# A change to a kernel

A Trainium2 kernel in raw Bass. Each change is traced through the code before it is run; then its result is given, and at the end why.

## The inputs

From the reference program:

~~~python
kernel_name = 'mk_xattn_ffn_d1_seqx_r8_f3c8b1'
~~~

The reference program's inputs, by name, type and shape:

~~~text
x: float32 [64, 64, 256]
ctx_2048: float32 [64, 64, 256]
L0_xattn_Wq: float32 [64, 64]
L0_xattn_bq: float32 [64]
L0_xattn_Wk: float32 [64, 64]
L0_xattn_bk: float32 [64]
L0_xattn_Wv: float32 [64, 64]
L0_xattn_bv: float32 [64]
L0_xattn_Wo: float32 [64, 64]
L0_xattn_bo: float32 [64]
L0_ffn_Wr: float32 [16, 256]
L0_ffn_bias: float32 [16]
L0_ffn_Wg: float32 [16, 256, 128]
L0_ffn_Wu: float32 [16, 256, 128]
L0_ffn_Wd: float32 [16, 128, 256]
L0_ffn_sWg: float32 [256, 128]
L0_ffn_sWu: float32 [256, 128]
L0_ffn_sWd: float32 [128, 256]
~~~

## The kernel

This version passes the check below. Parts that the changes do not touch are left out, as marked.

~~~python
# ... lines 1 to 3 stand in the diff
ALU = mybir.AluOpType
ACT = mybir.ActivationFunctionType
AX = mybir.AxisListType
F32 = mybir.dt.float32
BF16 = mybir.dt.bfloat16
I32 = mybir.dt.int32
class Step:
    def __init__(self, r, i=None, turn=4):
        self.r, self.i, self.turn = r, i, turn
    def batch(self, off=0):
        return self.r + off if self.i is None else self.turn * self.i + (self.r + off)
    def pair(self, off=0):
        h = (self.r + off) // 2
        return h if self.i is None else self.turn // 2 * self.i + h
    def mod(self, n, off=0):
        return (self.r + off) % n
    def odd_pair(self, off=0):
        return (self.r + off) // 2 % 2
# ... lines 22 to 24 left out
    def pairs(self, off, per=1, add=0):
        v = per * ((self.r + off) // 2) + add
        return v if self.i is None else (self.turn // 2 * per) * self.i + v
    def turns(self, off, n, per, add=0):
        v = per * ((self.r + off) // n) + add
        return v if self.i is None else (self.turn // n * per) * self.i + v
    def has(self, off, n=64):
        return self.i is not None or 0 <= self.r + off < n
def wait(eng, sem, value, most=None):
    if isinstance(value, int):
        if most is not None:
            value = min(value, most)
        if value <= 0:
            return
    eng.wait_ge(sem, value)
def xattn_moe(nc, x, ctx_in, w6, bias6, rope, ident_in, w_router, b_router, w_gu, w_down,
              shared_gu, shared_down, counts, below, out):
    NB, C, T = 64, 64, 256
    P = 128
    H, D = 8, 8
    ORDER = (0, 2, 4, 6, 1, 3, 5, 7)
    NP = NB // 2
    PARTS = 3
# ... lines 48 to 50 left out
    EPS = 1e-5
    E, I = 16, 128
    TT = NP
    NS = 80
    ROW = T + 4
    BIG = 1024.0
    REGION = 4224
# ... lines 58 to 65 stand in the diff
    scratch = nc.dram_tensor("parts", (NB, SLOTS, C, T), BF16, kind="Internal").ap()
    with ExitStack() as stack:
# ... lines 68 to 71 left out
        def sem(name):
            return stack.enter_context(nc.semaphore(name))
        X = sb("X", [P, NP, T])
# ... lines 75 to 77 left out
        bias = sb("bias", [P, 6])
# ... lines 79 to 103 left out
        O = sb("O", [P, T])
# ... lines 105 to 108 left out
        mv2 = sb("mv2", [P, 2, 2])
        vv = sb("vv", [P, 2, 4])
        newton = sb("newton", [P, 3])
        ring = sb("ring", [P, RING, ROW])
        xT_all = sb("xT_all", [P, TT, 2, P])
        xTs = [xn[:, i].rearrange("p (c n) -> p c n", c=2) for i in range(2)]
        blank = sb("blank", [P, ROW])[:]
# ... lines 116 to 118 left out
        late = parts_sb[:].bitcast(F32)
        sgu = late[:, 0:512].rearrange("p (c i) -> p c i", c=2)
        sd = late[:, 512:768]
        cnt = sb("cnt", [P, E + TT + NS + E * E])
        low = sb("low", [P, 2, P])
        br = sb("br", [P, E])
        LG = sb("LG", [P, TT * E])
        route_sb = sb("route_sb", [P, 8, W])
        GE, PA, PB, OH0, OH1, MM = [route_sb[:, i] for i in range(6)]
        CU = [route_sb[:, 6 + i] for i in range(2)]
        ix = sb("ix", [P, 2, GROUP])[:]
        m1 = sb("m1", [P, 2, TT])[:]
        slot = sb("slot", [P, 2, TT], I32)
        small = sb("small", [P, 12, E])
        base, total, n_f, end, le, per, ones = [small[:, i] for i in range(7)]
        n_i, fill_at = small[:, 7].bitcast(I32), small[:, 8].bitcast(I32)
# ... lines 135 to 137 left out
        owner, first_row = table[:, 0], table[:, 1]
# ... lines 139 to 143 left out
        sg = work[:, 0:2].rearrange("p a b t -> p a (b t)")
        aT = [work[:, 2 + i].rearrange("p b t -> p (b t)") for i in range(2)]
# ... lines 146 to 153 left out
        bank_a = psum("bank_a")
        bank_b = psum("bank_b")
        tile_bank = (bank_a, bank_b)
        up_bank, mid_bank, down_bank = bank_st, (bank_o, bank_s[2]), bank_s[0:2]
        taken = [((n - 11) % 16 % 3, 1)[(n - 11) % 16 == 15] for n in range(2 * H)]
        S_BANK = (taken[:H], taken[H:])
# ... lines 160 to 203 left out
        s_x2 = sem("s_x2")
# ... lines 205 to 212 stand in the diff
        s_wx = sem("s_wx")
        s_wr = sem("s_wr")
        s_blank = sem("s_blank")
# ... lines 216 to 221 stand in the diff
        s_lge = sem("s_lge")
        s_pos = sem("s_pos")
        s_ex = sem("s_ex")
        s_rt = sem("s_rt")
        s_first = sem("s_first")
        s_fill_at = sem("s_fill_at")
# ... lines 228 to 234 left out
        s_sg = sem("s_sg")
        s_ssi = sem("s_ssi")
        s_sa = sem("s_sa")
        s_sd = sem("s_sd")
        s_sx = sem("s_sx")
# ... lines 240 to 243 left out
        s_a = sem("s_a")
        s_h = sem("s_h")
        s_he = sem("s_he")
        s_d = sem("s_d")
        s_ye = sem("s_ye")
        s_comb = sem("s_comb")
        s_hs = sem("s_hs")
        s_second = sem("s_second")
# ... lines 252 to 257 left out
        DRAIN = 64
        LOOP = None
        def steps(eng, step, first=FIRST, loop=LOOP, last=LAST, turn=4):
# ... lines 261 to 269 left out
        def implied(eng, at, sem_, value):
            if at.i is None:
                wait(eng, sem_, value)
        PAD = 64
# ... lines 274 to 280 stand in the diff
        @block.sync
        def _(sp):
            def load_x(g):
                sp.dma_start(X[:, 4 * g:4 * g + 4, :],
# ... lines 285 to 326 left out
            def step(at):
# ... lines 328 to 366 left out
                if at.has(5):
# ... lines 368 to 370 left out
                    dst = scratch.rearrange("(n b) s c t -> n b c s t", b=2)
                    for half in range(2):
                        to = dst[bass.ds(pair, 1), half:half + 1].rearrange("n b c s t -> (n b c) s t")
                        own = parts[C * half:C * half + C, at.odd_pair(5), qk_]
                        sp.dma_start(to[:, PARTS * qk_:PARTS * qk_ + PARTS], own).then_inc(s_ptw[n], 16)
                        if qk_:
# ... lines 377 to 396 stand in the diff
            sp.wait_ge(s_PV, 2 * NB)
# ... lines 398 to 404 stand in the diff
                    g, m = known(at.batch(3)), at.mod(4, 3)
                    for k in range(2):
                        sp.dma_start(pair_in[:, m, k], res[:, bass.ds(g, 1), k]
# ... lines 408 to 418 left out
        def _(pool):
# ... lines 420 to 426 left out
            nc.gpsimd.memset(blank, 0.0).then_inc(s_blank, 1)
            pool.wait_ge(s_blank, 1)
            nc.gpsimd.iota(blank[:, T:T + 1].bitcast(mybir.dt.int32), pattern=[[0, 1]], base=2 * TT * P,
                           channel_multiplier=1).then_inc(s_blank, 1)
            pool.wait_ge(s_blank, 2)
# ... lines 432 to 474 stand in the diff
                    wait(pool, s_rope, at.value(1, 7))
# ... lines 476 to 483 left out
                if at.has(2):
# ... lines 485 to 490 left out
                    nc.gpsimd.tensor_tensor(Mb[:, c, 1, :], M[:, c, :], Mb[:, c, 0, :],
                                            ALU.subtract).then_inc(s_msp, 1)
                if at.has(6):
                    p, h = at.odd_pair(6), at.mod(2)
                    wait(pool, s_p2, at.value(1, 7))
                    nc.gpsimd.tensor_tensor(parts[:, p, h, 2, :], rest[:, h], parts[:, p, h, 1, :],
# ... lines 497 to 504 stand in the diff
                        pool.compute_val(at.value(1, -3))
                    apart(pool)
                    wait(pool, s_ye, at.value(1, -3))
                    pool.indirect_dma_start(
# ... lines 509 to 511 left out
                        bounds_check=2 * TT * P - 1, oob_is_err=False).then_inc(s_put[at.mod(8, -4)], 16)
            steps(pool, put, 0, (8, 80), NS + 4, 8)
        @block.scalar
# ... lines 515 to 520 stand in the diff
                    for i in range(1, 4):
                        nc.scalar.activation(Qf[i][PAD:P], Qf[0][PAD:P], ACT.Copy).then_inc(s_padc, 1)
                        nc.scalar.activation(Kf[i][PAD:P], Kf[0][PAD:P], ACT.Copy).then_inc(s_padc, 1)
# ... lines 524 to 526 left out
                for k in range(H):
# ... lines 528 to 532 left out
                    if k == 1 and at.r % 2 == 0 and at.has(6):
                        p, pair = at.odd_pair(6), at.pair(6)
                        act.wait_ge(s_rstd1, 1 if at.i is None and pair < 4 else 2)
                        wait(act, s_proj, at.value(1, 3))
                        apart(act)
                        nc.scalar.activation(xn[:, p, :], X[:, bass.ds(pair, 1), :].rearrange("p a t -> p (a t)"),
                                             ACT.Identity, scale=rstd1[:, bass.ds(pair, 1)],
# ... lines 540 to 550 stand in the diff
                        wait(act, s_mr[m], at.turns(1, 2, 16))
                        nc.scalar.activation(Mt[:, m, :], bank_a[:].bitcast(BF16)[0:4 * H, 0:P], ACT.Copy).then_inc(s_tme, 1)
# ... lines 553 to 562 left out
                    if k == 7 and at.r % 2 == 0 and at.has(-2):
                        wait(act, s_BT, at.pairs(-2, add=1))
                        wait(act, s_WO, at.pairs(-2))
                        nc.scalar.activation(OT[:], bank_b[:, 0:T], ACT.Copy).then_inc(s_BTe, 1)
                    if k == 0 and at.r % 2 == 0 and at.has(-6):
                        wait(act, s_xt, at.pairs(-6, add=1))
# ... lines 569 to 578 stand in the diff
            nc.scalar.activation(prob[:, 0, :], prob[:, 1, :], ACT.Exp).then_inc(s_ex, 1)
            def tile(at, n, base):
                if at.has(0, n):
                    implied(act, at, s_g, at.value(1, base - 1))
                    wait(act, s_t, at.value(1, base + 1))
                    nc.scalar.activation(xTs[at.mod(2)][:], tile_bank[at.mod(2)][:, 0:2 * P]
# ... lines 585 to 607 stand in the diff
            def stats(first, end):
                for p in range(first, end + 1):
                    if p < end:
# ... lines 611 to 617 left out
            def scales(first, end):
# ... lines 619 to 621 left out
                nc.vector.scalar_tensor_tensor(shift1[:, first:end], mv1[:, first:end, 0], -1.0,
                                               rstd1[:, first:end], ALU.mult, ALU.mult).then_inc(s_rstd1, 1)
            stats(0, 4)
            dve.wait_ge(s_w, 48)
            nc.vector.tensor_copy(ident_b[:], ident[:]).then_inc(s_bo, 1)
# ... lines 627 to 633 stand in the diff
                dve.wait_ge(s_rt, done[0])
            def by_expert(t):
# ... lines 636 to 642 stand in the diff
                nc.vector.tensor_scalar(base, cnt[:, 0:E], 1024.0, float(REGION), ALU.add, ALU.mult).then_inc(s_const, 1)
                dve.wait_ge(s_const, 3)
# ... lines 645 to 703 stand in the diff
                if n == 3:
                    op = nc.vector.tensor_copy(n_f, n_i)
                if n == 4:
                    nc.vector.tensor_scalar(per, n_f, -float(P), float(REGION), ALU.mult, ALU.add)
                    op = nc.vector.tensor_tensor_scan(end, ones, n_f, 0.0, ALU.mult, ALU.add)
                if n == 5:
                    op = nc.vector.tensor_scalar(le, end, tile_no[:, 1:2], None, ALU.is_le)
                if n == 6:
                    nc.vector.tensor_reduce(tab_f[:, 2:3], le, AX.X, ALU.add)
                    op = nc.vector.tensor_tensor(per, per, le, ALU.mult)
                if n == 7:
                    nc.vector.tensor_scalar(tab_f[:, 0:1], tab_f[:, 2:3], float(E - 1), None, ALU.min)
                    op = nc.vector.tensor_reduce(tab_f[:, 3:4], per, AX.X, ALU.add)
                if n == 8:
                    op = nc.vector.scalar_tensor_tensor(tab_f[:, 1:2], tile_no[:, 1:2], float(P), tab_f[:, 3:4],
                                                        ALU.mult, ALU.add)
# ... lines 720 to 725 stand in the diff
                    if at.r % 2 == 1 and at.has(-3) and k == 3:
                        wait(dve, s_x2, at.pairs(-3, add=1))
                    if at.r % 2 == 1 and at.has(-3) and k == 4:
                        wait(dve, s_st2, at.pairs(-3, add=1))
# ... lines 730 to 737 left out
                    if k == 2 and at.r % 2 == 1 and at.has(-3):
                        pair = at.pair(-3)
# ... lines 740 to 743 left out
                    if k == 3 and at.r % 2 == 1 and at.has(-3):
                        nc.vector.bn_stats(st2[:], X[:, bass.ds(at.pair(-3), 1), :]
# ... lines 746 to 766 stand in the diff
                            constants()
                        wait(dve, s_lg, at.pairs(-6, add=1))
# ... lines 769 to 779 left out
                    if k == 5 and at.has(-1):
# ... lines 781 to 787 left out
                        half = at.mod(2, -1)
                        if half == 0:
                            wait(dve, s_BT, at.pairs(-1, add=-1))
                        nc.vector.tensor_tensor(
                            On[at.odd_pair(-1)][:, :, C * half:C * half + C]
                            .rearrange("p a (j g e) -> p a j g e", g=2, e=D), o[:, :, :, :, 0:D],
                            rden[:].rearrange("p (a j g o) -> p a j g o", a=2, g=2, o=1)
# ... lines 795 to 823 stand in the diff
                        nc.vector.tensor_tensor(by_expert(Lm), by_expert(LG), over_experts(m1[:, 0, :]),
                                                ALU.subtract).then_inc(s_ex, 1)
                if at.i is None and at.r in rest_of_pairs:
# ... lines 827 to 853 left out
            nc.vector.tensor_tensor(gate[:, 0, :], prob[:, 3, :], prob[:, 0, :], ALU.mult)
            then(nc.vector.tensor_tensor(gate[:, 1, :], prob[:, 1, :], prob[:, 0, :], ALU.mult))
# ... lines 856 to 861 stand in the diff
                    for n in range(4):
                        last = nc.vector.scalar_tensor_tensor(
                            (half_sum[4 * (g % 2) + n], X[:, 4 * g + n, :])[k], pair_in[:, g % 4, k, n, :],
# ... lines 865 to 872 stand in the diff
            pe.wait_ge(s_w, 48)
            nc.tensor.matmul(bank_a[:, 0:1], w[:, 5, :], bias[:, 5:6], start=True, stop=True).then_inc(s_bo, 1)
# ... lines 875 to 878 left out
            def readers(at, bank):
                even = at.r % 2 == 0
                if bank is bank_a:
                    return ((s_tme, at.value(1, 1), NB), (s_On, at.value(1, -1), NB),
                            (s_Ve, at.pairs(0 if even else 1, add=1), NP))
                last, norm = (-4, -8) if even else (-3, -7)
# ... lines 885 to 890 stand in the diff
                if group == 0:
                    wait(pe, s_Ve, at.pairs(0, add=1))
                    wait(pe, s_Oe, at.value(1, 0))
                b = at.mod(2, off)
                for chunk in range(2):
                    for j in range(4):
                        first = 32 * (H * (2 * chunk + b) + 2 * j + group) - (D + 1) * group
# ... lines 898 to 902 left out
            def step(at):
                even = at.r % 2 == 0
                for k in range(H):
# ... lines 906 to 944 left out
                    if even and k == 2 and at.has(-6):
# ... lines 946 to 948 left out
                        for c in range(2):
                            last = nc.tensor.matmul(bank_b[:, 0:E], xT_all[:, at.pair(-6), c, :], wr[:, c, :],
                                                    start=(c == 0), stop=(c == 1))
                        last.then_inc(s_lg, 1)
# ... lines 953 to 959 stand in the diff
                                            ident_b[:]).then_inc(s_TM, 1)
# ... lines 961 to 988 left out
                    if not even and k == 7 and at.has(-5):
                        wait(pe, s_xs, at.pairs(-5, add=1))
                        held(at, bank_b, (s_rope, at.value(1, 7), NB))
                        if at.i is None:
                            wait(pe, s_x2, at.pairs(-3, add=1), NP)
                        for c in range(2):
# ... lines 995 to 1011 stand in the diff
                                                    start=True, stop=True)
                        last.then_inc(s_tabt, 1)
                    n = shared_tile(at, k)
                    if n == 0:
# ... lines 1016 to 1035 stand in the diff
            pe.wait_ge(s_owner, 1)
            def tile(at, n, base, load, gate_up, down):
                if at.has(0, n):
# ... lines 1039 to 1041 left out
                    for c in range(2):
                        last = nc.tensor.transpose(tile_bank[at.mod(2)][:, P * c:P * c + P],
                                                   rows_[:, P * c:P * c + P], ident[:])
                    last.then_inc(s_t, 1)
                if at.has(-1, n):
# ... lines 1047 to 1053 stand in the diff
                        last = nc.tensor.matmul(up_bank[m][:, 0:2 * I], xTs[m][:, c, :], weights(c),
                                                start=(c == 0), stop=(c == 1))
                    last.then_inc(s_g, 1)
                if at.has(-2, n):
                    m = at.mod(2, -2)
                    implied(pe, at, s_he, at.value(1, base - 3))
                    wait(pe, s_a, at.value(1, base - 1))
                    nc.tensor.transpose(mid_bank[m][:, 0:P], ar[m][:], ident[:]).then_inc(s_h, 1)
# ... lines 1062 to 1068 stand in the diff
                    weights = down(at)
                    nc.tensor.matmul(down_bank[m][:, 0:T], aT[m][:, 0:P], weights,
                                     start=True, stop=True).then_inc(s_d, 1)
# ... lines 1072 to 1086 left out
            def expert_of(at, off):
                e = nc.values_load(owner[0:1, bass.ds(at.batch(off), 1)], engines=[mybir.EngineType.PE],
                                   min_val=0, max_val=E - 1,
                                   skip_runtime_bounds_check_because="a count of experts, at most E - 1 by its minimum")
# ... lines 1091 to 1096 stand in the diff
    from concourse.bass_utils import run_bass_kernel_spmd as run
    H, D, T = 8, 8, 256
# ... lines 1099 to 1117 left out
    E, P = 16, 128
# ... lines 1119 to 1133 left out
~~~

## The check

Each version is built for the chip and then run in the instruction-level simulator with its race detector on. The run must end, and the outputs must be finite and agree with the reference within bounds. A version can fail by a data race, a semaphore race, a deadlock, NaN or inf, wrong values, a read of memory that it has not written, or a refusal by the build. The simulator fills memory that was never written with NaN and refuses most reads of bytes that still belong to an earlier tile. The race detector takes semaphore waits and drains, with what follows from them, as order. Queue order serves between TensorE's matmuls and transposes, except in the row-tile case below; on another engine it does not order a compute instruction's write after an earlier compute instruction's read, whatever the distance. It also counts as data races, when nothing orders them, two engines on one PSUM bank and 32-partition quadrant, reads included; two matmuls from different row tiles of one tiling mode into one bank and quadrant; and two Pool instructions in which different Q7 cores both read or both write the same 16 partitions, the cores being counted from each operand's start partition. A wait on an engine's compute instruction covers its earlier compute instructions. Most reads of SBUF or PSUM bytes last written under another tensor's name are refused, padding included.

## Change 1, to the kernel above

~~~diff
--- before.py
+++ after.py
@@ -1,3 +1,4 @@
+import itertools
 from contextlib import ExitStack
 import concourse.bass as bass
 from concourse import mybir
@@ -58,8 +59,19 @@
     BLANK = E * REGION
     RING = 12
     GROUP = 4
+    SIZES = (4,) * 7 + (2, 2)
+    GROUPS = len(SIZES)
     W = GROUP * E
-    ROUTE = 20
+    def first_of(g):
+        return sum(SIZES[:g])
+    def ranked(g, ops):
+        return 1 + sum(16 + n for n in SIZES[:g]) + ops
+    def placed(g, k):
+        return ranked(g, 12 + SIZES[g] + 2 * k + 2)
+    EARLY = 18
+    SPOTS = ((64, 3), (64, 5), (64, 7), (65, 3), (65, 6), (66, 3), (68, 1), (68, 4), (68, 6), (69, 1), (69, 4),
+             (69, 6), (70, 0), (70, 2), (70, 4), (70, 6), (71, 0), (71, 2), (71, 4), (71, 6), (72, 0))
+    LATE_COPY = 28
     slots = nc.dram_tensor("slots", (BLANK + P, ROW), F32, kind="Internal").ap()
     results = nc.dram_tensor("results", (2 * TT * P, T), F32, kind="Internal").ap()
     SLOTS = PARTS + 2 * PARTS - 1
@@ -205,8 +217,6 @@
         s_st2 = sem("s_st2")
         s_guess = sem("s_guess")
         s_nw = sem("s_nw")
-        s_vv = sem("s_vv")
-        s_sh2 = sem("s_sh2")
         s_mv2 = sem("s_mv2")
         s_bo = sem("s_bo")
         s_beff = sem("s_beff")
@@ -216,6 +226,7 @@
         s_fill = sem("s_fill")
         s_id = sem("s_id")
         s_xs = sem("s_xs")
+        s_xc = sem("s_xc")
         s_xt = sem("s_xt")
         s_xte = sem("s_xte")
         s_lg = sem("s_lg")
@@ -274,7 +285,12 @@
         MINUS = -1.0058441162109375
         Qf, Kf = [q.bitcast(F32) for q in Q], [k.bitcast(F32) for k in K]
         def shared_tile(at, k):
-            return 4 * (at.r - DRAIN) + k // 2 if at.r >= DRAIN and k % 2 == 1 else -1
+            return SPOTS.index((at.r, k)) if (at.r, k) in SPOTS else -1
+        def fill_rows(half, engine):
+            _, rows = nc.values_load_multi_w_load_instructions(
+                fill_at[0:1, E // 2 * half:E // 2 * (half + 1)], engines=[engine], min_val=0, max_val=BLANK - P,
+                skip_runtime_bounds_check_because="a region's first row and a count of at most 4096")
+            return rows
         def apart(eng):
             eng.wait_ge(s_w, 48)
         block = stack.enter_context(nc.Block())
@@ -377,20 +393,20 @@
                             sp.dma_start(to[:, 2 * PARTS:SLOTS], own[:, 0:PARTS - 1, :]).then_inc(s_ptw[n], 16)
             steps(sp, step)
             sp.wait_ge(s_fill_at, 1)
-            for e in range(E):
-                row = nc.values_load(fill_at[0:1, e:e + 1], engines=[mybir.EngineType.SP],
-                                     min_val=0, max_val=BLANK - P,
-                                     skip_runtime_bounds_check_because="a region's first row and a count of at most 4096")
+            for row in fill_rows(0, mybir.EngineType.SP):
                 sp.dma_start(slots[bass.ds(row, P), :], blank).then_inc(s_fill, 16)
             def feed(at):
                 if at.has(0, NS):
                     read = known(at.value(1, -7))
-                    row = nc.values_load(first_row[0:1, bass.ds(at.batch(), 1)], engines=[mybir.EngineType.SP],
+                    row = early[at.r] if at.i is None and at.r < 8 else nc.values_load(first_row[0:1, bass.ds(at.batch(), 1)], engines=[mybir.EngineType.SP],
                                          min_val=0, max_val=BLANK,
                                          skip_runtime_bounds_check_because="at most the blank tile's row by its minimum")
                     alone(s_idc, read)
                     sp.dma_start(xg[:, at.mod(8), :], slots[bass.ds(row, P), :]).then_inc(s_xg[at.mod(8)], 16)
             sp.wait_ge(s_owner, 1)
+            _, early = nc.values_load_multi_w_load_instructions(
+                first_row[0:1, 0:8], engines=[mybir.EngineType.SP], min_val=0, max_val=BLANK,
+                skip_runtime_bounds_check_because="at most the blank tile's row by its minimum")
             sp.wait_ge(s_first, 16 * TT)
             sp.wait_ge(s_second, 16 * TT)
             sp.wait_ge(s_fill, 16 * (E + 1))
@@ -398,7 +414,7 @@
             steps(sp, feed, 0, (8, 72), NS, 8)
             for i in range(8):
                 sp.wait_ge(s_put[i], 16 * (NS // 8))
-            res = results[0:2 * TT * P].rearrange("(k g n p) t -> p g k n t", k=2, n=4, p=P)
+            res = results[0:2 * TT * P].rearrange("(k g p n) t -> p g k n t", k=2, n=4, p=P)
             def gather(at):
                 alone(s_comb, at.value(4, 0))
                 if at.has(3, TT // 4):
@@ -432,43 +448,52 @@
             nc.gpsimd.memset(ring[:, :, T + 1:ROW], 0.0).then_inc(s_id, 1)
             nc.gpsimd.iota(tile_no[:, 0:1].bitcast(I32), pattern=[[0, 1]], base=0,
                            channel_multiplier=1).then_inc(s_const, 1)
+            numbered = [1]
             def number(g, k):
                 first = GROUP * g % RING
-                wait(pool, (s_second, s_first)[k], 16 * GROUP * (g - 2 if k == 0 else g + 1))
-                nc.gpsimd.iota(ring[:, first:first + GROUP, T:T + 1].bitcast(I32), pattern=[[P, GROUP], [0, 1]],
-                               base=TT * P * k + GROUP * P * g, channel_multiplier=1).then_inc(s_id, 1)
-                pool.wait_ge(s_id, 2 + 2 * g + k)
-            def scatter(k, first, end):
-                pool.wait_ge(s_rt, 1 + ROUTE * (first // GROUP) + (18, 20)[k])
+                if GROUP * g < LATE_COPY:
+                    wait(pool, (s_second, s_first)[k], 16 * GROUP * (g - 2 if k == 0 else g + 1))
+                else:
+                    first = (first + GROUP * k) % RING
+                    wait(pool, s_second, 16 * GROUP * (g - 2 + k))
+                nc.gpsimd.iota(ring[:, first:first + GROUP, T:T + 1].bitcast(I32), pattern=[[1, GROUP], [0, 1]],
+                               base=TT * P * k + GROUP * P * g, channel_multiplier=GROUP).then_inc(s_id, 1)
+                numbered[0] += 1
+                pool.wait_ge(s_id, numbered[0])
+            def scatter(g, k, first, end):
+                pool.wait_ge(s_rt, placed(g, k))
+                if k == 1 and first >= LATE_COPY:
+                    pool.wait_ge(s_xc, (end - LATE_COPY) // 2)
                 for n in range(first, end):
+                    row = (n + GROUP * k if n >= LATE_COPY else n) % RING
                     pool.indirect_dma_start(
                         out=slots, out_offset=bass.IndirectOffsetOnAxis(ap=slot[:, k, n:n + 1], axis=0),
-                        in_=ring[:, n % RING, :], in_offset=None).then_inc((s_first, s_second)[k], 16)
+                        in_=ring[:, row, :], in_offset=None).then_inc((s_first, s_second)[k], 16)
             def step(at):
                 g, half = (at.r - 15) // 8, (at.r - 15) % 8 // 2
-                if at.r % 2 == 1 and 0 <= g < TT // GROUP - 2:
+                if at.r % 2 == 1 and 0 <= g < 6:
                     if half % 2 == 0:
                         number(g, half // 2)
                     n = GROUP * g + 2 * (half % 2)
-                    scatter(half // 2, n, n + 2)
+                    scatter(g, half // 2, n, n + 2)
+                if at.r == 63:
+                    number(7, 0)
+                    number(7, 1)
                 if at.r in (63, 65):
-                    g, k = TT // GROUP - 2, (at.r - 63) // 2
-                    number(g, k)
-                    scatter(k, GROUP * g, GROUP * g + GROUP)
+                    k = (at.r - 63) // 2
+                    number(6, k)
+                    scatter(6, k, 24, 28)
+                if at.r == 67:
+                    for k in range(2):
+                        scatter(7, k, 28, 30)
                 if at.r % 2 == 0 and at.has(-4):
                     p = at.odd_pair(-4)
-                    half, y, t = vv[:, p, 1:2], vv[:, p, 3:4], newton[:, 0:1]
+                    y, t = vv[:, p, 3:4], newton[:, 0:1]
                     wait(pool, s_guess, at.pairs(-4, add=1))
-                    n = 0
-                    for _ in range(3):
-                        for dst, a, b, op in ((t, y, y, ALU.mult), (t, t, half, ALU.mult),
-                                              (t, newton[:, 1:2], t, ALU.subtract), (y, y, t, ALU.mult)):
-                            wait(pool, s_nw, at.pairs(-4, 14, n))
-                            nc.gpsimd.tensor_tensor(dst, a, b, op).then_inc(s_nw, 1)
-                            n += 1
-                    wait(pool, s_nw, at.pairs(-4, 14, n))
+                    nc.gpsimd.tensor_tensor(y, vv[:, p, 0:1], newton[:, 1:2], ALU.pow).then_inc(s_nw, 1)
+                    wait(pool, s_nw, at.pairs(-4, 3, 1))
                     nc.gpsimd.tensor_tensor(t, mv2[:, p, 0:1], y, ALU.mult).then_inc(s_nw, 1)
-                    wait(pool, s_nw, at.pairs(-4, 14, n + 1))
+                    wait(pool, s_nw, at.pairs(-4, 3, 2))
                     nc.gpsimd.tensor_tensor(vv[:, p, 0:1], newton[:, 2:3], t, ALU.subtract).then_inc(s_nw, 1)
                 if at.has(6):
                     p, h = at.odd_pair(6), at.mod(2)
@@ -497,8 +522,7 @@
                                             ALU.subtract).then_inc(s_pt, 1)
             steps(pool, step)
             for k in range(2):
-                number(TT // GROUP - 1, k)
-                scatter(k, TT - GROUP, TT)
+                scatter(8, k, 30, 32)
             def put(at):
                 if at.has(-4, NS):
                     if at.i is not None:
@@ -515,6 +539,11 @@
         def _(act):
             act.wait_ge(s_mv1, 4)
             nc.scalar.activation(std1[:, 0:4], mv1[:, 0:4, 1], ACT.Sqrt, bias=eps[:, 0:1]).then_inc(s_std1, 1)
+            fills = []
+            def shared_silu(n):
+                wait(act, s_sa, n - 1)
+                wait(act, s_sg, n + 1)
+                nc.scalar.activation(sg[:, n % 2, 0:I], up_bank[n % 2][:, 0:I], ACT.Silu).then_inc(s_ssi, 1)
             def step(at):
                 if at.i is None and at.r == -5:
                     act.wait_ge(s_pad, 3)
@@ -540,11 +569,17 @@
                                              bias=shift1[:, bass.ds(pair, 1)]).then_inc(s_xn, 1)
                     if k == 6 and at.r % 2 == 0 and at.has(-4):
                         p = at.odd_pair(-4)
-                        wait(act, s_nw, at.pairs(-4, 14, 14))
+                        wait(act, s_nw, at.pairs(-4, 3, 3))
                         wait(act, s_second, at.pairs(-4, 16, 16 - 16 * RING))
                         apart(act)
                         nc.scalar.activation(ring[:, at.pair(-4) % RING, 0:T], X[:, bass.ds(at.pair(-4), 1), :].rearrange("p a t -> p (a t)"),
                                              ACT.Identity, scale=vv[:, p, 3:4], bias=vv[:, p, 0:1]).then_inc(s_xs, 1)
+                        if at.r in (64, 66):
+                            first = (LATE_COPY + at.r - 64) % RING
+                            act.wait_ge(s_id, 15)
+                            act.wait_ge(s_xs, at.pair(-4) + 1)
+                            nc.scalar.activation(ring[:, first + GROUP:first + GROUP + 2, 0:T],
+                                                 ring[:, first:first + 2, 0:T], ACT.Copy).then_inc(s_xc, 1)
                     if k == 2 and at.has(1):
                         m = at.mod(2, 1)
                         wait(act, s_TM, at.value(1, 2))
@@ -569,10 +604,13 @@
                         nc.scalar.activation(xT_all[:, at.pair(-6)], bank_b[:, 0:2 * P].rearrange("p (c n) -> p c n", c=2),
                                              ACT.Copy).then_inc(s_xte, 1)
                     n = shared_tile(at, k)
-                    if 0 <= n < TT:
-                        wait(act, s_sa, n - 1)
-                        wait(act, s_sg, n + 1)
-                        nc.scalar.activation(sg[:, n % 2, 0:I], up_bank[n % 2][:, 0:I], ACT.Silu).then_inc(s_ssi, 1)
+                    if 0 <= n < EARLY:
+                        shared_silu(n)
+                    if (at.r, k) == (69, 7):
+                        act.wait_ge(s_fill_at, 1)
+                        fills.extend(fill_rows(1, mybir.EngineType.Activation))
+                    if at.r >= 70 and k % 2 == 1 and (at.r - 70) * 4 + k // 2 < E // 2:
+                        act.dma_start(slots[bass.ds(fills[(at.r - 70) * 4 + k // 2], P), :], blank).then_inc(s_fill, 16)
             steps(act, step)
             act.wait_ge(s_ex, 1)
             nc.scalar.activation(Le[:], Lm[:], ACT.Exp).then_inc(s_ex, 1)
@@ -585,23 +623,26 @@
                                          .rearrange("p (c n) -> p c n", c=2), ACT.Copy).then_inc(s_te, 1)
                 if at.has(-3, n):
                     if at.i is None and at.r == 3:
-                        act.wait_ge(s_sd, TT)
+                        act.wait_ge(s_sd, EARLY)
                     implied(act, at, s_d, at.value(1, base - 4))
                     wait(act, s_h, at.value(1, base - 2))
                     nc.scalar.activation(aT[at.mod(2, -3)][:, 0:P], mid_bank[at.mod(2, -3)][:, 0:P],
                                          ACT.Copy).then_inc(s_he, 1)
                 if at.has(-1, n):
                     if at.i is None and at.r == 1:
-                        act.wait_ge(s_sa, TT)
+                        act.wait_ge(s_sa, EARLY)
                     implied(act, at, s_a, at.value(1, base - 2))
                     wait(act, s_g, at.value(1, base))
                     nc.scalar.activation(sg[:, at.mod(2, -1), 0:I], up_bank[at.mod(2, -1)][:, 0:I],
                                          ACT.Silu).then_inc(s_si, 1)
             steps(act, lambda at: tile(at, NS, 0), 0, (8, 80), NS + 3, 8)
+            act.wait_ge(s_a, NS)
+            for n in range(EARLY, TT):
+                shared_silu(n)
         @block.vector
         def _(dve):
             nc.vector.memset(eps[:], EPS)
-            nc.vector.memset(newton[:, 1:2], 1.5)
+            nc.vector.memset(newton[:, 1:2], -0.5)
             nc.vector.memset(newton[:, 2:3], 0.0)
             for piece, fill in ((Qf[0][PAD:P], 0.0), (Kf[0][PAD:MROW], 0.0), (Kf[0][MROW:P], MINUS)):
                 nc.vector.memset(piece, fill).then_inc(s_pad, 1)
@@ -627,7 +668,7 @@
             scales(0, 4)
             dve.wait_ge(s_bo, 2)
             nc.vector.tensor_tensor(beff[:], bank_a[:, 0:1], bias[:, 4:5], ALU.add).then_inc(s_beff, 1)
-            done = [1 + ROUTE * (TT // GROUP)]
+            done = [ranked(GROUPS, 0)]
             def then(ins):
                 done[0] += 1
                 ins.then_inc(s_rt, 1)
@@ -636,7 +677,8 @@
                 return t[:].rearrange("p (n e) -> p n e", e=E)
             def over_experts(v, n=TT):
                 return v.rearrange("p (n o) -> p n o", o=1).to_broadcast([P, n, E])
-            number = cnt[:, 0:E].rearrange("p (o e) -> p o e", o=1).to_broadcast([P, GROUP, E])
+            def numbers(size):
+                return cnt[:, 0:E].rearrange("p (o e) -> p o e", o=1).to_broadcast([P, size, E])
             def constants():
                 nc.vector.memset(ones, 1.0)
                 nc.vector.memset(CU[0][:, 0:E], 0.0).then_inc(s_const, 1)
@@ -645,59 +687,77 @@
                 nc.vector.tensor_copy(tile_no[:, 1:2], tile_no[:, 0:1].bitcast(I32))
                 nc.vector.tensor_copy(CU[0][0:1, 0:E], base[0:1]).then_inc(s_rt, 1)
             def route(g, n):
-                first = GROUP * g
-                tiles = slice(first, first + GROUP)
-                cu = CU[g % 2]
-                position = bank_a[:, 0:W]
+                first, size = first_of(g), SIZES[g]
+                tiles, cols = slice(first, first + size), E * size
+                cu, last = CU[g % 2], n - 12 - size
+                position = bank_a[:, 0:cols]
+                ge, pa, pb, oh0, oh1, mm = (t[:, 0:cols] for t in (GE, PA, PB, OH0, OH1, MM))
                 k, m = n // 6, n % 6
-                logits, chosen = (((LG[:, E * first:E * first + W], OH0), (PA, OH1))[k]) if n < 12 else (None, None)
-                wait(dve, s_rt, 1 + ROUTE * g + n)
+                logits, chosen = ((LG[:, E * first:E * first + cols], oh0), (pa, oh1), (None, None), (None, None))[k]
+                wait(dve, s_rt, ranked(g, n))
                 if n == 0:
-                    wait(dve, s_lge, first + GROUP)
+                    wait(dve, s_lge, first + size)
                 if n < 12 and m == 0:
                     op = nc.vector.tensor_reduce(m1[:, k, tiles], by_expert(logits), AX.X, ALU.max)
                 if n < 12 and m == 1:
-                    op = nc.vector.tensor_tensor(by_expert(GE), by_expert(logits), over_experts(m1[:, k, tiles], GROUP),
+                    op = nc.vector.tensor_tensor(by_expert(ge), by_expert(logits), over_experts(m1[:, k, tiles], size),
                                                  ALU.is_ge)
                 if n < 12 and m == 2:
-                    op = nc.vector.tensor_tensor(by_expert(PB), by_expert(GE), number, ALU.mult)
+                    op = nc.vector.tensor_tensor(by_expert(pb), by_expert(ge), numbers(size), ALU.mult)
                 if n < 12 and m == 3:
-                    op = nc.vector.tensor_reduce(ix[:, k, :], by_expert(PB), AX.X, ALU.min)
+                    op = nc.vector.tensor_reduce(ix[:, k, 0:size], by_expert(pb), AX.X, ALU.min)
                 if n < 12 and m == 4:
-                    op = nc.vector.tensor_tensor(by_expert(chosen), number, over_experts(ix[:, k, :], GROUP), ALU.is_equal)
+                    op = nc.vector.tensor_tensor(by_expert(chosen), numbers(size), over_experts(ix[:, k, 0:size], size),
+                                                 ALU.is_equal)
                 if n == 5:
-                    op = nc.vector.scalar_tensor_tensor(PA, OH0, -3e38, logits, ALU.mult, ALU.add)
+                    op = nc.vector.scalar_tensor_tensor(pa, oh0, -3e38, logits, ALU.mult, ALU.add)
                 if n == 11:
-                    op = nc.vector.tensor_tensor(MM, OH0, OH1, ALU.add)
-                if 12 <= n < 16:
+                    op = nc.vector.tensor_tensor(mm, oh0, oh1, ALU.add)
+                if n >= 12 and last < 0:
                     j = n - 12
-                    to = cu[:, E * j + E:E * j + 2 * E] if j < GROUP - 1 else CU[(g + 1) % 2][:, 0:E]
+                    to = cu[:, E * j + E:E * j + 2 * E] if j < size - 1 else CU[(g + 1) % 2][:, 0:E]
                     op = nc.vector.tensor_tensor(to, cu[:, E * j:E * j + E], MM[:, E * j:E * j + E], ALU.add)
-                if n in (16, 18):
+                if last in (0, 2):
                     wait(dve, s_pos, g + 1)
-                    if g == TT // GROUP - 1:
+                    if g == GROUPS - 1:
                         dve.wait_ge(s_carry, 1)
-                    op = nc.vector.tensor_tensor((PB, GE)[n // 18], position, (OH0, OH1)[n // 18], ALU.mult)
-                if n in (17, 19):
-                    op = nc.vector.tensor_reduce(slot[:, n // 19, tiles], by_expert((PB, GE)[n // 19]), AX.X, ALU.max)
+                    op = nc.vector.tensor_tensor((pb, ge)[last // 2], position, (oh0, oh1)[last // 2], ALU.mult)
+                if last in (1, 3):
+                    op = nc.vector.tensor_reduce(slot[:, last // 2, tiles], by_expert((pb, ge)[last // 2]), AX.X, ALU.max)
                 op.then_inc(s_rt, 1)
+            DUE = {(64, 6): (7, range(0, 3)), (64, 7): (7, range(3, 6)), (65, 5): (7, range(6, 10)),
+                   (65, 7): (7, range(10, 14)), (66, 4): (7, range(14, 16)), (66, 5): (7, range(16, 18)),
+                   (68, 3): (8, range(0, 4)), (68, 5): (8, range(4, 8)), (68, 7): (8, range(8, 12)),
+                   (69, 0): (8, range(12, 14)), (69, 3): (8, range(14, 18))}
             def due(at, k):
                 g, phase = (at.r - 12) // 8, (at.r - 12) % 8
-                if not 0 <= g < TT // GROUP:
+                if (at.r, k) in DUE:
+                    return DUE[at.r, k]
+                if not 0 <= g < 7:
                     return g, ()
                 if phase == 0:
                     return g, range(2 * k - 6, 2 * k - 4) if k >= 3 else ()
-                if g == TT // GROUP - 1:
-                    return g, {(1, 0): (10, 11, 12, 13), (1, 1): (14, 15), (1, 4): (16, 17), (1, 5): (18, 19)}.get((phase, k), ())
                 return g, {(1, 0): (10, 11), (1, 1): (12, 13), (1, 2): (14, 15), (1, 7): (16, 17),
                            (2, 0): (18, 19)}.get((phase, k), ())
+            def shared_products(n, first, end):
+                if first <= n - 1 < end:
+                    j = n - 1
+                    wait(dve, s_sd, j - 1)
+                    wait(dve, s_ssi, j + 1)
+                    nc.vector.tensor_tensor(aT[j % 2][:, 0:P], sg[:, j % 2, 0:I], up_bank[j % 2][:, I:2 * I],
+                                            ALU.mult).then_inc(s_sa, 1)
+                if first <= n - 3 < end:
+                    j = n - 3
+                    wait(dve, s_sd, j + 1)
+                    nc.vector.tensor_tensor(X[:, j, :], X[:, j, :], down_bank[j % 2][:, 0:T],
+                                            ALU.add).then_inc(s_sx, 1)
             def tables(n):
                 wait(dve, s_tab, n)
                 if n == 0:
                     dve.wait_ge(s_carry, 1)
-                    op = nc.vector.tensor_tensor(total, bank_a[:, W:W + E], base, ALU.subtract)
+                    op = nc.vector.tensor_tensor(total, bank_a[:, 256 - E:256], base, ALU.subtract)
                 if n == 1:
-                    nc.vector.tensor_copy(fill_at, bank_a[:, W:W + E]).then_inc(s_fill_at, 1)
+                    nc.vector.tensor_copy(fill_at, bank_a[:, 256 - E:256]).then_inc(s_fill_at, 1)
                     op = nc.vector.tensor_scalar(n_i, total, float(P - 1), None, ALU.add)
                 if n == 2:
                     op = nc.vector.tensor_scalar(n_i, n_i, 7, None, ALU.logical_shift_right)
@@ -720,6 +780,7 @@
                 if n == 9:
                     op = nc.vector.tensor_scalar(tab_f[:, 1:2], tab_f[:, 1:2], float(BLANK), None, ALU.min)
                 op.then_inc(s_tab, 1)
+            TABLES = {(69, 5): (0, 1, 2), (69, 7): (3, 4, 5), (70, 1): (6, 7), (70, 3): (8, 9)}
             rest_of_pairs = {-6: (4, 6), -5: (6, 14), -4: (14, 23), -3: (23, NP)}
             def step(at):
                 for k in range(H):
@@ -746,21 +807,10 @@
                                            .rearrange("p a t -> p (a t)")).then_inc(s_st2, 1)
                     if k == 4 and at.r % 2 == 1 and at.has(-3):
                         nc.vector.bn_aggr(mv2[:, at.odd_pair(-3), :], st2[:]).then_inc(s_mv2, 1)
-                    if k < 3 and at.r % 2 == 0 and at.has(-4):
-                        v = vv[:, at.odd_pair(-4)]
-                        if k == 0:
-                            wait(dve, s_mv2, at.pairs(-4, add=1))
-                            nc.vector.tensor_scalar(v[:, 0:1], mv2[:, at.odd_pair(-4), 1:2], EPS, None,
-                                                    ALU.add).then_inc(s_vv, 1)
-                        if k == 1:
-                            wait(dve, s_vv, at.pairs(-4, add=1))
-                            nc.vector.tensor_scalar(v[:, 1:2], v[:, 0:1], 0.5, None, ALU.mult)
-                            nc.vector.tensor_scalar(v[:, 2:3].bitcast(I32), v[:, 0:1].bitcast(I32), 1, None,
-                                                    ALU.logical_shift_right).then_inc(s_sh2, 1)
-                        if k == 2:
-                            wait(dve, s_sh2, at.pairs(-4, add=1))
-                            nc.vector.tensor_scalar(v[:, 3:4].bitcast(I32), v[:, 2:3].bitcast(I32), -1.0,
-                                                    float(0x5F3759DF), ALU.mult, ALU.add).then_inc(s_guess, 1)
+                    if k == 0 and at.r % 2 == 0 and at.has(-4):
+                        wait(dve, s_mv2, at.pairs(-4, add=1))
+                        nc.vector.tensor_scalar(vv[:, at.odd_pair(-4), 0:1], mv2[:, at.odd_pair(-4), 1:2], EPS, None,
+                                                ALU.add).then_inc(s_guess, 1)
                     if k == 2 and at.r % 2 == 0 and at.has(-6):
                         if at.i is None and at.r == 6:
                             dve.wait_ge(s_wr, 64)
@@ -795,29 +845,16 @@
                             .to_broadcast([P, 2, H // 2, 2, D]),
                             ALU.mult).then_inc(s_On, 1)
                     n = shared_tile(at, k)
-                    if 1 <= n < TT + 1:
-                        j = n - 1
-                        wait(dve, s_sd, j - 1)
-                        wait(dve, s_ssi, j + 1)
-                        nc.vector.tensor_tensor(aT[j % 2][:, 0:P], sg[:, j % 2, 0:I], up_bank[j % 2][:, I:2 * I],
-                                                ALU.mult).then_inc(s_sa, 1)
-                    if 3 <= n < TT + 3:
-                        j = n - 3
-                        wait(dve, s_sd, j + 1)
-                        nc.vector.tensor_tensor(X[:, j, :], X[:, j, :], down_bank[j % 2][:, 0:T],
-                                                ALU.add).then_inc(s_sx, 1)
+                    shared_products(n, 0, EARLY)
                     g, ops = due(at, k)
                     for n in ops:
                         route(g, n)
-                    if (at.r, k) == (69, 6):
-                        tables(0)
-                        tables(1)
-                    if at.r == 70 and k < 8:
-                        tables(2 + k)
-                    if (at.r, k) == (71, 2):
+                    for t in TABLES.get((at.r, k), ()):
+                        tables(t)
+                    if (at.r, k) == (70, 6):
                         dve.wait_ge(s_tabt, 1)
                         nc.vector.tensor_copy(table[:], bank_a[0:1, 2 * P:4 * P].rearrange("p (a n) -> p a n", a=2)).then_inc(s_owner, 1)
-                    if (at.r, k) == (71, 4):
+                    if (at.r, k) == (71, 1):
                         dve.wait_ge(s_PV, 2 * NB)
                         dve.wait_ge(s_BT, NP)
                         nc.vector.tensor_tensor(prob[:, 1, :], m1[:, 1, :], m1[:, 0, :], ALU.subtract)
@@ -856,6 +893,7 @@
             def combine(g):
                 dve.wait_ge(s_y[g % 4], 32 * (g // 4 + 1))
                 wait(dve, s_comb, 4 * (g - 1))
+                dve.wait_ge(s_sx, 4 * g + 4)
                 for k in range(2):
                     if k == 1:
                         dve.wait_ge(s_hs, 4 * g + 4)
@@ -865,8 +903,14 @@
                             gate[:, k, 4 * g + n:4 * g + n + 1], (X[:, 4 * g + n, :], half_sum[4 * (g % 2) + n])[k],
                             ALU.mult, ALU.add)
                         last.then_inc((s_hs, s_comb)[k], 1)
+            dve.wait_ge(s_d, NS)
+            late = iter(range(EARLY + 1, TT + 3))
+            for n in itertools.islice(late, 11):
+                shared_products(n, EARLY, TT)
             for g in range(TT // 4):
                 combine(g)
+                for n in itertools.islice(late, 2):
+                    shared_products(n, EARLY, TT)
         @block.tensor
         def _(pe):
             pe.wait_ge(s_wd, 32)
@@ -885,6 +929,21 @@
                 return ((s_rope, at.value(1, 6), NB), (s_BTe, at.pairs(last, add=1), NP),
                         (s_x2, at.pairs(-4 if even else -5, add=1), NP),
                         (s_xte, at.pairs(norm if even else -7, add=1), NP), (s_lge, at.pairs(norm, add=1), NP))
+            def shared_matmuls(n, first, end):
+                if first <= n < end:
+                    wait(pe, s_sa, n - 1)
+                    wait(pe, s_xte, n + 1)
+                    for u in range(2):
+                        for c in range(2):
+                            last = nc.tensor.matmul(up_bank[n % 2][:, I * u:I * u + I], sgu[:, c, I * u:I * u + I],
+                                                    xT_all[:, n, c, :], start=(c == 0), stop=(c == 1))
+                    last.then_inc(s_sg, 1)
+                if first <= n - 2 < end:
+                    j = n - 2
+                    wait(pe, s_sa, j + 1)
+                    wait(pe, s_sx, j - 1)
+                    nc.tensor.matmul(down_bank[j % 2][:, 0:T], aT[j % 2][:, 0:P], sd[:],
+                                     start=True, stop=True).then_inc(s_sd, 1)
             def values(at, group):
                 off = -group
                 wait(pe, s_exp, at.value(8, 8 * off + 4 * group + 4))
@@ -953,7 +1012,7 @@
                     if k == 2 and at.has(1):
                         wait(pe, s_msp, at.value(1, 2))
                         if at.r % 8 == 6 and at.r >= 14:
-                            wait(pe, s_rt, 1 + ROUTE * ((at.r - 14) // 8) + 19)
+                            wait(pe, s_rt, placed((at.r - 14) // 8, 1) - 1)
                         held(at, bank_a, (s_On, at.value(1, -1), NB) if even else (s_Ve, at.pairs(1, add=1), NP))
                         nc.tensor.transpose(bank_a[:].bitcast(BF16)[0:4 * H, 0:P],
                                             Mb[:, at.mod(2, 1)].rearrange("p a h -> p (a h)"),
@@ -995,17 +1054,18 @@
                             last = nc.tensor.transpose(bank_b[:, P * c:P * c + P],
                                                        ring[:, at.pair(-5) % RING, P * c:P * c + P], ident[:])
                         last.then_inc(s_xt, 1)
-                    g = (at.r - 13) // 8
-                    last_group = g == TT // GROUP - 1
-                    if at.r % 8 == 5 and 0 <= g < TT // GROUP and k == (2 if last_group else 6):
-                        wait(pe, s_rt, 1 + ROUTE * g + 16)
+                    g = {(66, 1): 7, (69, 2): 8}.get((at.r, k), (at.r - 13) // 8 if at.r % 8 == 5 and k == 6 else -1)
+                    if (at.r, k) in ((66, 1), (69, 2)) or 0 <= g < 7:
+                        cols = E * SIZES[g]
+                        wait(pe, s_rt, ranked(g, 12 + SIZES[g]))
                         held(at, bank_a, (s_On, at.value(1, 0), NB))
-                        nc.tensor.matmul(bank_a[:, 0:W], low[:, 0, :], MM, start=True, stop=False)
-                        nc.tensor.matmul(bank_a[:, 0:W], low[:, 1, :], CU[g % 2], start=False, stop=True).then_inc(s_pos, 1)
-                        if last_group:
-                            nc.tensor.matmul(bank_a[:, W:W + E], low[:, 1, :], CU[(g + 1) % 2][:, 0:E],
+                        nc.tensor.matmul(bank_a[:, 0:cols], low[:, 0, :], MM[:, 0:cols], start=True, stop=False)
+                        nc.tensor.matmul(bank_a[:, 0:cols], low[:, 1, :], CU[g % 2][:, 0:cols], start=False,
+                                         stop=True).then_inc(s_pos, 1)
+                        if g == GROUPS - 1:
+                            nc.tensor.matmul(bank_a[:, 256 - E:256], low[:, 1, :], CU[(g + 1) % 2][:, 0:E],
                                              start=True, stop=True).then_inc(s_carry, 1)
-                    if (at.r, k) == (71, 0):
+                    if (at.r, k) == (70, 5):
                         pe.wait_ge(s_tab, 10)
                         for c in range(2):
                             last = nc.tensor.matmul(bank_a[0:1, P * (2 + c):P * (3 + c)], tab_f[:, c:c + 1], ident[:],
@@ -1016,20 +1076,7 @@
                         pe.wait_ge(s_late, 32)
                         pe.wait_ge(s_exp, H * NB)
                         pe.wait_ge(s_red, H * NB)
-                    if 0 <= n < TT:
-                        wait(pe, s_sa, n - 1)
-                        wait(pe, s_xte, n + 1)
-                        for u in range(2):
-                            for c in range(2):
-                                last = nc.tensor.matmul(up_bank[n % 2][:, I * u:I * u + I], sgu[:, c, I * u:I * u + I],
-                                                        xT_all[:, n, c, :], start=(c == 0), stop=(c == 1))
-                        last.then_inc(s_sg, 1)
-                    if 2 <= n < TT + 2:
-                        j = n - 2
-                        wait(pe, s_sa, j + 1)
-                        wait(pe, s_sx, j - 1)
-                        nc.tensor.matmul(down_bank[j % 2][:, 0:T], aT[j % 2][:, 0:P], sd[:],
-                                         start=True, stop=True).then_inc(s_sd, 1)
+                    shared_matmuls(n, 0, EARLY)
             pe.wait_ge(s_bo, 2)
             pe.wait_ge(s_zero, 7)
             steps(pe, step)
@@ -1047,7 +1094,7 @@
                     m = at.mod(2, -1)
                     implied(pe, at, s_te, at.value(1, base))
                     if at.i is None and at.r == 1:
-                        pe.wait_ge(s_sa, TT)
+                        pe.wait_ge(s_sa, EARLY)
                         pe.wait_ge(s_gu, 16 * 8)
                     weights = gate_up(at)
                     for c in range(2):
@@ -1062,7 +1109,7 @@
                 if at.has(-4, n):
                     m = at.mod(2, -4)
                     if at.i is None and at.r == 4:
-                        pe.wait_ge(s_sx, TT)
+                        pe.wait_ge(s_sx, EARLY)
                         pe.wait_ge(s_wx, 16 * 4)
                     implied(pe, at, s_ye, at.value(1, base - 5))
                     implied(pe, at, s_he, at.value(1, base - 3))
@@ -1091,6 +1138,11 @@
                 expert[(at.i is None, at.r + off)] = e
                 return e
             steps(pe, lambda at: tile(at, NS, 0, slot_rows, slot_gate_up, slot_down), 0, (8, 80), NS + 4, 8)
+            pe.wait_ge(s_a, NS)
+            for n in range(EARLY, TT + 2):
+                if n == EARLY + 2:
+                    pe.wait_ge(s_ye, NS)
+                shared_matmuls(n, EARLY, TT)
 def kernel(**inputs):
     import numpy as np
     import concourse.bacc as bacc
~~~

### Trace

1. Hunks in diff order.
- Import of itertools.
- `SIZES`, `first_of`, `ranked`, `placed`, `EARLY`, `SPOTS`, `LATE_COPY`: routing in 9 groups, shared tiles in 21 spots.
- `s_vv`, `s_sh2` go; `s_xc` comes.
- `shared_tile` and `fill_rows`.
- SP: 8 fills, the `early` row registers, and the `res` layout.
- Pool: `number`, `scatter`, and `pow` for the reciprocal root.
- ACT: `ring` copy, `shared_silu`, fills, late silus.
- DVE: `route`, `DUE`, `TABLES`, `shared_products`, the combine wait, the late products.
- PE: `shared_matmuls`, position matmuls, late matmuls; expert waits drop from `TT` to `EARLY`.

2. Do the `s_rt` counts agree? `ranked(g, ops)` sums 16+size per group. Size 4 gives 12 + 4 + 4 = 20 and size 2 gives 18. `placed(0,0)` is 1+18 and `placed(0,1)` is 1+20. For g=7: base 141, `placed(7,1)` = 159 = `ranked(8,0)`. `done` is 177. `route` runs `last = n-12-size`; for size 2, n=12,13 are the carries and n=14..17 the positions. The tuple indexed by `k = n // 6` has four entries and n reaches 19, so k=3 is legal.

3. Is group 7 ready when DVE starts? (64,6) waits `s_lge` 30. At (64,2) pair 29 is handled, so it is met. PE at (66,1) waits `ranked(7,14)`, supplied at (65,7); DVE reads `bank_a` at (66,4) after `s_pos` 8. Group 8 begins at (68,3) with `s_lge` 32, from pair 31 at (68,2). PE at (69,2) needs op 13, done at (69,0), and reads happen at (69,3). At (69,6) the fallback gives g=7, which `0 <= g < 7` rejects, so there is no second matmul.

4. Does a `bank_a` write meet a reader? At (66,1) `held` concerns values capped at NB, and the last `On` is batch 63 at r=64. Group 7's reads are covered for (69,2) by `ranked(8,14)`. Carry goes to columns 240:256, apart from 0:32. Its `start=True` clears bits only, not data, per the Trainium skill's PSUM page, and the position group has ended. `tables(0)` waits `s_carry`; PE at (70,5) waits `s_tab` 10, which covers both reads. `s_owner` follows at (70,6).

5. Ring rows for pairs 28 to 31: k=0 uses rows 4..7, k=1 rows 8..11. `number(7,0)` waits `s_second` 320 and `number(7,1)` 384, which is pairs up to 23. At r=63 exactly 24 second scatters have been issued (the last at r=61), so 384 means all have landed and no deadlock arises. The k=1 rows last served pairs 20..23, so they are free. `s_id`: 1 + 12 = 13, then 14 and 15 for group 7; the ACT copy waits 15. At r=64 rows 8:10 copy 4:6, at r=66 rows 10:12 copy 6:8, after `s_xs` 31 and 32. Scatter k=1 waits `s_xc` 1 at end 30 and 2 at end 32. `scatter(8,...)` needs no new ids because `number(7,k)` filled all four rows.

6. Do ids match the gather? Base `TT*P*k + 512*g`, step 1 in n and 4 in p: row (k, g, p, n). `res` is "(k g p n)". Consistent. Blank ids start at 2·TT·P and are out of bounds for put, hence dropped.

7. `vv` without the Newton steps. DVE writes column 0 at k=0, then `s_guess`. Pool: pow into column 3; wait 3·pair+1; t; wait 3·pair+2; column 0. ACT waits 3·pair+3. Is ACT's old read of the same slot (pair−2) ordered before DVE's write? DVE at r−2, k=2 waited `s_lg` for pair−2, and that matmul follows `s_xte`, `s_xt`, `s_xs`. Pool inherits it by `s_guess`. Reuse of t: the wait 3·pair+1 covers the earlier pair's third operation. newton[:,1:2] is −0.5 from DVE's memset, earlier than `s_guess`. The Trainium skill does not say whether the Pool engine takes `pow`; operands are all SBUF [P,1].

8. Fills. SP does 8; ACT does (70..71, odd k), numbers 0..7. The total 16·(E+1) stays as before. ACT reads `fill_at` after `s_fill_at` 1, set at (69,5), ahead of (69,7). `blank`: Pool waited `s_blank` 2 before the `tile_no` iota, DVE waited `s_const` 3, and `s_fill_at` carries that to ACT. `early` is loaded after `s_owner` and used for r below 8 only.

9. Shared tiles, first part. SPOTS holds 3+2+1+3+3+4+4+1 = 21 entries, index 0..20. Silu stops at 17, products at n=18, down matmuls at n=19, X adds at n=20. All reach 18. Middle trip n=5 on PE at (66,3): `s_sa` 4 and `s_sx` 2, both supplied by DVE at n=4. The expert phase waits for `EARLY` before reusing sg, up, aT and down, so no hang at 32.

10. Shared tiles, late part. ACT and PE wait `s_a` NS: sg and up banks are read out. DVE waits `s_d` NS before writing aT. PE waits `s_ye` NS at n=20, before its first down matmul. PE n=20 needs `s_sa` 19 from DVE n=19, which needs `s_ssi` 19 and `s_sg` 19 from tile 18. DVE n=21 adds tile 18 after `s_sd` 19. No cycle.

11. Combine order. `late` is 19..34. Eleven trips end at n=29, `s_sx` 27. combine(0) needs 4. After it 30, 31 give 29; after combine(1), 31; after combine(2), 32. combine(6) needs 28 and combine(7) 32; both are met by then. The wait also orders the X read after the add on the same queue.

12. Late reads of `xT_all`, `sgu` and `sd` now run beside the experts' remains and the gathers into `pair_in`. The definitions of `pair_in`, `half_sum` and the expert weights are left out, so an overlap cannot be read from the page. The printed names `xT_all` and `parts_sb` show none.

13. `table`, `prob` work moved to (71,1): it keeps `s_PV` 2·NB and `s_BT` NP; `m1` comes from group 8, done at (69,3).

14. Weighing: no printed line leads to a fault. The residual risks are an unseen alias of `xT_all` or `parts_sb`, and `pow` on Pool. The riskiest new access is the late write of aT by DVE after ACT's expert copies, closed by `dve.wait_ge(s_d, NS)`. The forecast is a pass.

Verdict before the run: it passes the check (chance of passing: 77 in 100).

### Result

The version passed the check. It also gave the right result on a Trainium2 chip.

## Why change 1 passed

A near version failed with a semaphore race:

~~~text
SemaphoreRace: Activation (I-4766) waits for semaphore $204 s_second >= 336, which can be met by Pool (I-2611) (incremented it to 336) and also by Pool (I-2614) (incremented it to 352): on hardware the wait may pass after either.
~~~

From that version to this one (the hunks that bear on the fault; 2 others are left out):

~~~diff
--- before.py
+++ after.py
@@ -475,11 +477,11 @@
                     n = GROUP * g + 2 * (half % 2)
                     scatter(g, half // 2, n, n + 2)
+                if at.r == 63:
+                    number(7, 0)
+                    number(7, 1)
                 if at.r in (63, 65):
                     k = (at.r - 63) // 2
                     number(6, k)
                     scatter(6, k, 24, 28)
-                if at.r == 65:
-                    number(7, 0)
-                    number(7, 1)
                 if at.r == 67:
                     for k in range(2):
@@ -573,8 +575,10 @@
                         nc.scalar.activation(ring[:, at.pair(-4) % RING, 0:T], X[:, bass.ds(at.pair(-4), 1), :].rearrange("p a t -> p (a t)"),
                                              ACT.Identity, scale=vv[:, p, 3:4], bias=vv[:, p, 0:1]).then_inc(s_xs, 1)
-                        if at.pair(-4) >= LATE_COPY:
-                            act.wait_ge(s_second, 16 * (at.pair(-4) - 7))
-                            nc.scalar.activation(ring[:, (at.pair(-4) + GROUP) % RING, 0:T], X[:, at.pair(-4), :],
-                                                 ACT.Identity, scale=vv[:, p, 3:4], bias=vv[:, p, 0:1]).then_inc(s_xc, 1)
+                        if at.r in (64, 66):
+                            first = (LATE_COPY + at.r - 64) % RING
+                            act.wait_ge(s_id, 15)
+                            act.wait_ge(s_xs, at.pair(-4) + 1)
+                            nc.scalar.activation(ring[:, first + GROUP:first + GROUP + 2, 0:T],
+                                                 ring[:, first:first + 2, 0:T], ACT.Copy).then_inc(s_xc, 1)
                     if k == 2 and at.has(1):
                         m = at.mod(2, 1)
~~~

The likeliest break was the second copy of the last four tiles into ring rows 8 to 11, which pairs 20 to 23 used before.

The near version guarded it in ACT with `act.wait_ge(s_second, 16 * (at.pair(-4) - 7))`. For pair 28, at r = 60, that is 336. At r = 59 Pool runs `scatter(5, 1, 20, 22)`, whose increments lead to 336 and 352; likely these are the two in the message. `number(5, 1)` had waited for `s_first` 384 just before them, so it covers second scatters only to tile 19, 320. The older ACT wait, 272 for pair 28, lies below that.

The new version waits `act.wait_ge(s_id, 15)` instead. Only `number(7, 1)` brings `s_id` to 15, after Pool waits for `s_second` 384. At r = 63 exactly 24 second scatters have been issued and 24 × 16 = 384, so every one must have landed. `number(7, 0)` waits for 320, already covered.

The deciding rule, that a wait on DMA increments that is not already covered by an earlier wait races with an increment it did not count when that increment is ordered neither after the wait nor after the increments it counted, fits the message; the Trainium skill's DMA page warns likewise that DMAs in flight sharing a semaphore can satisfy a partial count early.

The trace in hindsight. Step 5 decided it: 24 second scatters issued by r = 63, so 384 "means all have landed", and ids 14 and 15 precede the copy. It did not ask whether the partial counts 320 and 272 could be ambiguous; `number(5, 1)` covers both. Step 14 named the late aT write as the riskiest access, while the near run failed on the ring copy.

Step 13 slips in one place: the `table` copy moved to (70, 6), as step 4 says, and only the `prob` work moved to (71, 1).

Steps 7 and 12 left doubts open: `pow` on Pool, and aliases in left-out definitions. The simulator run found no fault in either, and the right result on the chip supports `pow` there.

To carry over. When an engine is made to wait on a semaphore that several in-flight DMAs raise, check that the awaited count equals everything issued, is already covered by an earlier wait, or that every increment beyond it is ordered after the wait or after the increments it counts; otherwise wait on a single instruction that follows such a full count.
